# Residual add of a per-sample gathered matrix product in split fp32r

A Trainium2 kernel in raw Bass, and a series of changes to it. Each change is traced through the code, then its result is given.

For each of 8 samples the kernel adds `T[itok - 1] @ x` to `x`, as 32 units of 128 output rows, handled in 16 pairs. Each operand is split into a high and a low fp32r part with `RADIX` 4096; the tensor engine forms `same` (high times high plus low times low) and `diff` (product of the differences), and `x - (diff - 4097 * same)` is the result. The scalar engine cuts the high parts, copies `xH` to PSUM and seeds `diff` with the scaled `same`; Pool and the vector engine make the low and difference parts, and the vector engine also transposes T in 32×32 blocks and writes `out_sb`. The sync engine loads T and most of x and stores nearly all results, and the scalar queue does the rest. All engines run fixed instruction lists, ordered across engines by counting semaphores, with slots of x, T and `out_sb` reused only after such waits.

## The reference

~~~python
import numpy as np
import jax
import jax.numpy as jnp
def _softmax(x, axis=-1):
    return jax.nn.softmax(x, axis=axis)
def _gelu(x):
    return jax.nn.gelu(x, approximate=True)
def _silu(x):
    return jax.nn.silu(x)
def _sigmoid(x):
    return jax.nn.sigmoid(x)
def _layernorm(x, axis=-1, eps=1e-05):
    m = jnp.mean(x, axis=axis, keepdims=True)
    v = jnp.var(x, axis=axis, keepdims=True)
    return (x - m) / jnp.sqrt(v + eps)
def _scatter_add(tgt, idx, src, axis=0):
    return tgt.at[idx].add(src)
def _segment_sum(src, seg, n):
    return jax.ops.segment_sum(src, seg, n)
kernel_name = 'mk_cond_resid_d1_seqx_r2_a8e0ed'
def setup_inputs(seed: int=0):
    np.random.seed(seed)
    _w = jnp.asarray
    def _rec_inputs():
        import jax
        import jax.numpy as jnp
        _rk = jax.random.key(seed)
        x = -0.0001546 + 1 * jax.random.normal(jax.random.fold_in(_rk, 1), (8, 512, 512), jnp.float32)
        _lenS = 512 - jax.random.randint(jax.random.fold_in(_rk, 7), (8,), 0, max(1, 512 // 4) + 1, jnp.int32)
        _lenS2 = 512 - jax.random.randint(jax.random.fold_in(_rk, 8), (8,), 0, max(1, 512 // 4) + 1, jnp.int32)
        itok_B_1_98 = jax.random.randint(jax.random.fold_in(_rk, 11), (8,), 1, 99, jnp.int32)
        return (x, itok_B_1_98)
    x, itok_B_1_98 = _rec_inputs()
    def _L0_cond_setup():
        import jax, jax.numpy as jnp
        import numpy as np
        B = 128
        D = 512
        K = 100
        key = jax.random.key(seed)
        kx, kt, ks = jax.random.split(key, 3)
        x = jax.random.normal(kx, (B, D, D), dtype=jnp.float32)
        T = jax.random.normal(kt, (K, D, D), dtype=jnp.float32)
        fwd_steps = jax.random.randint(ks, (B,), 1, K + 1, dtype=jnp.int64)
        return {'x': x, 'fwd_steps': fwd_steps, 'T': T}
    _L0_cond_all = _L0_cond_setup()
    _L0_cond_in = {k: v for k, v in _L0_cond_all.items() if k in ('T',)}
    del _L0_cond_all
    return {'x': x, 'itok_B_1_98': itok_B_1_98, 'L0_cond_T': _L0_cond_in['T']}
def reference(x, itok_B_1_98, L0_cond_T):
    import jax
    import jax.numpy as jnp
    def _L0_cond_ref(x, fwd_steps, T):
        import jax, jax.numpy as jnp
        import numpy as np
        B = 128
        D = 512
        K = 100
        Tb = T[fwd_steps - 1]
        return jnp.einsum('bij,bjk->bik', Tb, x)
    x = x + _L0_cond_ref(x, itok_B_1_98, L0_cond_T)
    return x
_drawn_inputs = setup_inputs
def setup_inputs(seed=0):
    import zlib
    import numpy as np
    out = dict(_drawn_inputs(seed))
    spreads = {}
    factors = {}
    for name, (base, spread) in spreads.items():
        noise = np.random.default_rng([zlib.crc32(name.encode()), seed]).standard_normal(out[name].shape)
        drawn = base * np.exp(spread * noise) if base else spread * noise
        out[name] = jnp.asarray(drawn.astype(out[name].dtype))
    for name, factor in factors.items():
        out[name] = (out[name] * factor).astype(out[name].dtype)
    return out
~~~

## The kernel

This version passes the check below.

~~~python
import concourse.bass as bass
from concourse import mybir
from contextlib import ExitStack
def cond_resid(nc, x, itok, T, out):
    fp32 = mybir.dt.float32
    fp32r = mybir.dt.float32r
    ALU = mybir.AluOpType
    COPY = mybir.ActivationFunctionType.Copy
    B, D, _ = x.shape
    K = T.shape[0]
    P = 128
    N = D // P
    Q = 32
    G = P // Q
    UNITS = B * N
    PAIRS = UNITS // 2
    X_SLOTS, T_SLOTS, X_SETS, T_SETS, OUT_SLOTS = 4, 2, 3, 4, 2
    RADIX = 4096.0
    LEAN = 1.0 - 0.5 / RADIX
    WARM = 6
    x_part = x.rearrange("b (g u c) k -> b g c u k", g=G, c=Q)
    out_part = out.rearrange("b (g u c) k -> b g c u k", g=G, c=Q)
    T_part = T.rearrange("t (m n q) (g c) -> t g q m n c", n=N, q=Q, g=G)
    itok_row = itok.rearrange("(a b) -> a b", a=1)
    ctx = ExitStack()
    with ctx:
        sb = lambda name, shape, dt: ctx.enter_context(nc.sbuf_tensor(name, shape, dt))
        ps = lambda name, shape: ctx.enter_context(nc.psum_tensor(name, shape, fp32))
        sem = lambda name: ctx.enter_context(nc.semaphore(name))
        x_sb = [sb(f"x_sb{s}", [P, N, D], fp32) for s in range(X_SLOTS)]
        first_T = sb("first_T", [P, G, P], fp32)
        T_sb = [sb(f"T_sb{s}", [P, G, N, P], fp32) for s in range(T_SLOTS)]
        xH = [sb(f"xH{s}", [P, N, D], fp32r) for s in range(X_SETS)]
        xL = [sb(f"xL{s}", [P, N, D], fp32r) for s in range(X_SETS)]
        xD = [sb(f"xD{s}", [P, N, D], fp32r) for s in range(X_SETS)]
        TH_r = [sb(f"TH_r{s}", [P, 2, N, P], fp32r) for s in range(T_SETS)]
        TL = [sb(f"TL{s}", [P, 2, N, P], fp32r) for s in range(T_SETS)]
        TD_r = [sb(f"TD_r{s}", [P, 2, N, P], fp32r) for s in range(T_SETS)]
        out_sb = [sb(f"out_sb{s}", [P, N, D], fp32) for s in range(OUT_SLOTS)]
        eye = sb("eye", [P, P], fp32)
        turned = ps("turned", [P, 2, N, P])
        xH_copy = ps("xH_copy", [P, 2, D])
        same = [ps(f"same{i}", [P, D]) for i in range(2)]
        diff = [ps(f"diff{i}", [P, D]) for i in range(2)]
        eye_step = sem("eye_step")
        x_loaded = [sem(f"x_loaded{s}") for s in range(X_SLOTS)]
        first_T_loaded = sem("first_T_loaded")
        T_loaded = [sem(f"T_loaded{s}") for s in range(T_SLOTS)]
        turned_ready = sem("turned_ready")
        TH_ready = sem("TH_ready")
        TL_ready = sem("TL_ready")
        TD_ready = sem("TD_ready")
        xH_ready = sem("xH_ready")
        xH_copied = sem("xH_copied")
        first_xL_ready = [sem(f"first_xL_ready{n}") for n in range(N)]
        xL_ready = sem("xL_ready")
        xD_ready = sem("xD_ready")
        same_ready = sem("same_ready")
        seeded = sem("seeded")
        diff_ready = sem("diff_ready")
        sum_ready = sem("sum_ready")
        stored = [sem(f"stored{s}") for s in range(OUT_SLOTS)]
        last_stored = sem("last_stored")
        block = ctx.enter_context(nc.Block())
        def T_pairs(k):
            return [p for p in ([1, 2] if k == 0 else [k + 2]) if p < PAIRS]
        def x_halves(k):
            return [h for h in ([2, 3] if k == 0 else [k + 3]) if h < 2 * B]
        def half(tiles, h):
            return tiles[h // 2 % X_SETS][:, 2 * (h % 2):2 * (h % 2) + 2]
        def load_x(eng, b, g):
            s = b % X_SLOTS
            eng.dma_start(x_sb[s][g * Q:(g + 1) * Q], x_part[b, g]).then_inc(x_loaded[s], 16)
        def store(eng, b, g, tiles, done):
            eng.dma_start(out_part[b, g, :, tiles], out_sb[b % OUT_SLOTS][g * Q:(g + 1) * Q, tiles]).then_inc(done, 16)
        @block.sync
        def _(sp):
            def matrix(b):
                t = sp.value_load(itok_row[0:1, bass.ds(b, 1)]) - 1
                t = t + (t < 0) * K
                t = t * (t > 0)
                t = t + (t > K - 1) * (K - 1 - t)
                return sp.snap(t, min_val=0, max_val=K - 1)
            def load_T(t, b, g):
                sp.dma_start(T_sb[b % T_SLOTS][g * Q:(g + 1) * Q],
                             T_part[bass.ds(t, 1), g].rearrange("a q m n c -> (a q) m n c")
                             ).then_inc(T_loaded[b % T_SLOTS], 16)
            t = matrix(0)
            for g in range(G):
                sp.dma_start(first_T[g * Q:(g + 1) * Q],
                             T_part[bass.ds(t, 1), g, :, :, 0].rearrange("a q m c -> (a q) m c")
                             ).then_inc(first_T_loaded, 16)
            for g in range(G):
                load_T(t, 0, g)
            for g in range(G):
                load_x(sp, 1, g)
            t = matrix(1)
            for g in range(G):
                load_T(t, 1, g)
            for b in range(2, X_SLOTS):
                for g in range(G):
                    load_x(sp, b, g)
            for b in range(B):
                if b + T_SLOTS < B:
                    t = matrix(b + T_SLOTS)
                    sp.wait_ge(turned_ready, (b + 1) * N)
                    for g in range(G):
                        load_T(t, b + T_SLOTS, g)
                if b < B - 1:
                    sp.wait_ge(sum_ready, (b + 1) * N)
                    for g in range(G):
                        store(sp, b, g, slice(0, N), stored[b % OUT_SLOTS])
                    if b + X_SLOTS < B:
                        for g in range(G):
                            load_x(sp, b + X_SLOTS, g)
            sp.wait_ge(sum_ready, UNITS - 1)
            for g in range(G):
                store(sp, B - 1, g, slice(0, N - 1), last_stored)
            sp.wait_ge(sum_ready, UNITS)
            for g in range(G // 2):
                store(sp, B - 1, g, slice(N - 1, N), last_stored)
            sp.wait_ge(last_stored, 16 * 2 * G)
            for s in range(OUT_SLOTS):
                sp.wait_ge(stored[s], 16 * G * ((B - 2 - s) // OUT_SLOTS + 1))
        @block.scalar
        def _(act):
            def cut_x(b, u):
                act.wait_ge(x_loaded[b % X_SLOTS], 16 * G)
                nc.scalar.activation(xH[0][:, u], x_sb[0][:, u], COPY, scale=LEAN).then_inc(xH_ready, 1)
            def cut_x_half(h):
                b = h // 2
                act.wait_ge(x_loaded[b % X_SLOTS], 16 * G * (b // X_SLOTS + 1))
                if b >= X_SETS:
                    act.wait_ge(same_ready, (b - X_SETS + 1) * N)
                i = 2 * (h % 2)
                nc.scalar.activation(half(xH, h), x_sb[b % X_SLOTS][:, i:i + 2], COPY, scale=LEAN).then_inc(xH_ready, 2)
            def copy_xH_half(h):
                act.wait_ge(xH_ready, 2 * h + 2)
                if h > 2:
                    act.wait_ge(xD_ready, 2 * h)
                nc.scalar.activation(xH_copy[:], half(xH, h).bitcast(fp32), COPY).then_inc(xH_copied, 2)
            def cut_T(U):
                act.wait_ge(turned_ready, U + 1)
                nc.scalar.activation(TH_r[U // 2][:, U % 2], turned[:, U % 2], COPY, scale=LEAN / RADIX).then_inc(TH_ready, 1)
            def cut_T_pair(p):
                act.wait_ge(turned_ready, 2 * p + 2)
                if p >= T_SETS:
                    act.wait_ge(same_ready, 2 * (p - T_SETS) + 2)
                    act.wait_ge(TD_ready, 2 * (p - T_SETS) + 2)
                nc.scalar.activation(TH_r[p % T_SETS][:], turned[:], COPY, scale=LEAN / RADIX).then_inc(TH_ready, 2)
            def seed(U):
                act.wait_ge(same_ready, U + 1)
                if U >= 2:
                    act.wait_ge(sum_ready, U - 1)
                nc.scalar.activation(diff[U % 2][:], same[U % 2][:], COPY, scale=-(RADIX + 1.0)).then_inc(seeded, 1)
            for g in range(G):
                load_x(act, 0, g)
            cut_x(0, 0)
            cut_x(0, 1)
            cut_T(0)
            cut_x(0, 2)
            cut_x(0, 3)
            cut_T(1)
            for k in range(PAIRS):
                seed(2 * k)
                for p in T_pairs(k)[:1]:
                    cut_T_pair(p)
                for h in x_halves(k)[:1]:
                    cut_x_half(h)
                seed(2 * k + 1)
                for h in x_halves(k)[:1]:
                    copy_xH_half(h)
                for p in T_pairs(k)[1:]:
                    cut_T_pair(p)
                for h in x_halves(k)[1:]:
                    cut_x_half(h)
                    copy_xH_half(h)
            act.wait_ge(sum_ready, UNITS)
            for g in range(G // 2, G):
                store(act, B - 1, g, slice(N - 1, N), last_stored)
        @block.gpsimd
        def _(pool):
            nc.gpsimd.memset(eye[:], 0.0).then_inc(eye_step, 1)
            pool.wait_ge(eye_step, 1)
            nc.gpsimd.affine_select(out=eye[:], in_=eye[:], compare_op=ALU.not_equal, fill=1.0,
                                    base=0, pattern=[[-1, P]], channel_multiplier=1).then_inc(eye_step, 1)
            def first_xL(u):
                pool.wait_ge(xH_ready, u + 1)
                nc.gpsimd.tensor_tensor(xL[0][:, u], x_sb[0][:, u], xH[0][:, u].bitcast(fp32), ALU.subtract
                                        ).then_inc(first_xL_ready[u], 1)
            def cut_x_half(h):
                b, i = h // 2, 2 * (h % 2)
                pool.wait_ge(xH_ready, 2 * h + 2)
                nc.gpsimd.tensor_tensor(half(xL, h), x_sb[b % X_SLOTS][:, i:i + 2], half(xH, h).bitcast(fp32),
                                        ALU.subtract).then_inc(xL_ready, 2)
            def cut_T(U):
                pool.wait_ge(TL_ready, U + 1)
                nc.gpsimd.tensor_tensor(TD_r[U // 2][:, U % 2], TH_r[U // 2][:, U % 2].bitcast(fp32),
                                        TL[U // 2][:, U % 2].bitcast(fp32), ALU.subtract).then_inc(TD_ready, 1)
            def cut_T_pair(p):
                s = p % T_SETS
                pool.wait_ge(TL_ready, 2 * p + 2)
                if p >= T_SETS:
                    pool.wait_ge(diff_ready, 2 * (p - T_SETS) + 2)
                nc.gpsimd.tensor_tensor(TD_r[s][:], TH_r[s][:].bitcast(fp32), TL[s][:].bitcast(fp32), ALU.subtract
                                        ).then_inc(TD_ready, 2)
            for u in (0, 2, 3):
                first_xL(u)
            cut_T(0)
            cut_T(1)
            for k in range(PAIRS):
                for h in x_halves(k)[:1]:
                    cut_x_half(h)
                for p in T_pairs(k)[:1]:
                    cut_T_pair(p)
                for h in x_halves(k)[1:]:
                    cut_x_half(h)
                for p in T_pairs(k)[1:]:
                    cut_T_pair(p)
        @block.vector
        def _(dve):
            def first_xL(u):
                dve.wait_ge(xH_ready, u + 1)
                nc.vector.tensor_tensor(xL[0][:, u], x_sb[0][:, u], xH[0][:, u].bitcast(fp32), ALU.subtract
                                        ).then_inc(first_xL_ready[u], 1)
            def first_xD(u):
                dve.wait_ge(first_xL_ready[u], 1)
                nc.vector.scalar_tensor_tensor(xD[0][:, u], xL[0][:, u].bitcast(fp32), -RADIX,
                                               xH[0][:, u].bitcast(fp32), ALU.mult, ALU.add).then_inc(xD_ready, 1)
            def cut_x_half(h):
                dve.wait_ge(xL_ready, 2 * h - N + 2)
                dve.wait_ge(xH_copied, 2 * h - N + 2)
                if h // 2 >= X_SETS:
                    dve.wait_ge(diff_ready, (h // 2 - X_SETS + 1) * N)
                nc.vector.scalar_tensor_tensor(half(xD, h), half(xL, h).bitcast(fp32), -RADIX, xH_copy[:],
                                               ALU.mult, ALU.add).then_inc(xD_ready, 2)
            def turn(U):
                b, n = U // N, U % N
                if U == 0:
                    dve.wait_ge(first_T_loaded, 16 * G)
                    rows = first_T[:]
                else:
                    dve.wait_ge(T_loaded[b % T_SLOTS], 16 * G * (b // T_SLOTS + 1))
                    rows = T_sb[b % T_SLOTS][:, :, n]
                if U >= 2:
                    dve.wait_ge(TL_ready, U - 1)
                nc.vector.transpose(turned[:, U % 2].rearrange("p u (m q) -> p m u q", q=Q),
                                    rows.rearrange("p m (u c) -> p m u c", c=Q)).then_inc(turned_ready, 1)
            def cut_T(U):
                dve.wait_ge(TH_ready, U + 1)
                nc.vector.scalar_tensor_tensor(TL[U // 2][:, U % 2], TH_r[U // 2][:, U % 2].bitcast(fp32), -RADIX,
                                               turned[:, U % 2], ALU.mult, ALU.add).then_inc(TL_ready, 1)
            def cut_T_pair(p):
                s = p % T_SETS
                dve.wait_ge(TH_ready, 2 * p + 2)
                nc.vector.scalar_tensor_tensor(TL[s][:], TH_r[s][:].bitcast(fp32), -RADIX, turned[:],
                                               ALU.mult, ALU.add).then_inc(TL_ready, 2)
            def sum_up(U):
                b, n = U // N, U % N
                dve.wait_ge(diff_ready, U + 1)
                if n == 0 and b >= OUT_SLOTS:
                    dve.wait_ge(stored[b % OUT_SLOTS], 16 * G * (b // OUT_SLOTS))
                nc.vector.tensor_tensor(out_sb[b % OUT_SLOTS][:, n], x_sb[b % X_SLOTS][:, n], diff[U % 2][:],
                                        ALU.subtract).then_inc(sum_ready, 1)
            turn(0)
            first_xL(1)
            cut_T(0)
            first_xD(1)
            first_xD(0)
            turn(1)
            cut_T(1)
            first_xD(2)
            first_xD(3)
            for k in range(PAIRS):
                for p in T_pairs(k)[:1]:
                    turn(2 * p)
                    turn(2 * p + 1)
                if k:
                    sum_up(2 * k - 1)
                for p in T_pairs(k)[:1]:
                    cut_T_pair(p)
                sum_up(2 * k)
                for h in x_halves(k)[:1]:
                    cut_x_half(h)
                for p in T_pairs(k)[1:]:
                    turn(2 * p)
                    turn(2 * p + 1)
                    cut_T_pair(p)
                for h in x_halves(k)[1:]:
                    cut_x_half(h)
            sum_up(UNITS - 1)
        @block.tensor
        def _(pe):
            def warm_up():
                for i in range(2):
                    for j in range(N):
                        nc.tensor.matmul(diff[i][:, j * P:(j + 1) * P], eye[:], eye[:], start=(j == 0), stop=(j == N - 1))
                for _ in range(WARM):
                    nc.tensor.matmul(same[1][:, 0:P], eye[:], eye[:], start=True, stop=True)
            def multiply_same(U):
                b, n = U // N, U % N
                p, i, s = U // 2 % T_SETS, U % 2, b % X_SETS
                if U >= 2:
                    pe.wait_ge(seeded, U - 1)
                pe.wait_ge(TH_ready, U + 1)
                for j in range(N):
                    if n == 0:
                        pe.wait_ge(xH_ready, b * N + j + 1)
                    nc.tensor.matmul(same[U % 2][:], TH_r[p][:, i, j], xH[s][:, j], start=(j == 0), stop=False)
                pe.wait_ge(TL_ready, U + 1)
                for j in range(N):
                    if n == 0 and b == 0:
                        pe.wait_ge(first_xL_ready[j], 1)
                    elif n == 0:
                        pe.wait_ge(xL_ready, (b - 1) * N + j + 1)
                    done = nc.tensor.matmul(same[U % 2][:], TL[p][:, i, j], xL[s][:, j], start=False, stop=(j == N - 1))
                done.then_inc(same_ready, 1)
            def multiply_diff(U):
                b, n = U // N, U % N
                p, i, s = U // 2 % T_SETS, U % 2, b % X_SETS
                pe.wait_ge(seeded, U + 1)
                pe.wait_ge(TD_ready, U + 1)
                for j in range(N):
                    if n == 0:
                        pe.wait_ge(xD_ready, max(2, b * N + j + 1))
                    done = nc.tensor.matmul(diff[U % 2][:], TD_r[p][:, i, j], xD[s][:, j], start=False,
                                            stop=(j == N - 1), skip_group_check=True)
                done.then_inc(diff_ready, 1)
            pe.wait_ge(eye_step, 2)
            warm_up()
            for U in range(UNITS):
                multiply_same(U)
                if U:
                    multiply_diff(U - 1)
            multiply_diff(UNITS - 1)
def kernel(x, itok_B_1_98, L0_cond_T):
    import numpy as np
    import concourse.bacc as bacc
    from concourse.bass_utils import run_bass_kernel_spmd
    nc = bacc.Bacc("TRN2", target_bir_lowering=False, num_devices=1)
    arrays, args = {}, []
    for name, a in (("x", x), ("itok", itok_B_1_98), ("T", L0_cond_T)):
        arrays[name] = np.ascontiguousarray(a)
        args.append(nc.dram_tensor(name, arrays[name].shape, mybir.dt.from_np(arrays[name].dtype),
                                   kind="ExternalInput").ap())
    out = nc.dram_tensor("out", arrays["x"].shape, mybir.dt.float32, kind="ExternalOutput").ap()
    cond_resid(nc, *args, out)
    return run_bass_kernel_spmd(nc, [arrays], core_ids=[0]).results[0]["out"]
~~~

## The check

Each version is built for the chip and then run in the instruction-level simulator with its race detector on. The run must end, and the outputs must be finite and agree with the reference within bounds. A version can fail by a data race (a PSUM bank conflict among them), a semaphore race, a deadlock, NaN or inf, wrong values, a read of memory that it has not written, or a refusal by the build. The simulator fills memory that was never written with NaN and refuses most reads of bytes that still belong to an earlier tile.

## Change 1, to the kernel above

~~~diff
--- before.py
+++ after.py
@@ -17,7 +17,7 @@
     X_SLOTS, T_SLOTS, X_SETS, T_SETS, OUT_SLOTS = 4, 2, 3, 4, 2
     RADIX = 4096.0
     LEAN = 1.0 - 0.5 / RADIX
-    WARM = 6
+    WARM = 14
     x_part = x.rearrange("b (g u c) k -> b g c u k", g=G, c=Q)
     out_part = out.rearrange("b (g u c) k -> b g c u k", g=G, c=Q)
     T_part = T.rearrange("t (m n q) (g c) -> t g q m n c", n=N, q=Q, g=G)
@@ -36,6 +36,7 @@
         TH_r = [sb(f"TH_r{s}", [P, 2, N, P], fp32r) for s in range(T_SETS)]
         TL = [sb(f"TL{s}", [P, 2, N, P], fp32r) for s in range(T_SETS)]
         TD_r = [sb(f"TD_r{s}", [P, 2, N, P], fp32r) for s in range(T_SETS)]
+        rest = [sb(f"rest{i}", [P, D], fp32) for i in range(2)]
         out_sb = [sb(f"out_sb{s}", [P, N, D], fp32) for s in range(OUT_SLOTS)]
         eye = sb("eye", [P, P], fp32)
         turned = ps("turned", [P, 2, N, P])
@@ -56,7 +57,7 @@
         xL_ready = sem("xL_ready")
         xD_ready = sem("xD_ready")
         same_ready = sem("same_ready")
-        seeded = sem("seeded")
+        rest_ready = sem("rest_ready")
         diff_ready = sem("diff_ready")
         sum_ready = sem("sum_ready")
         stored = [sem(f"stored{s}") for s in range(OUT_SLOTS)]
@@ -148,11 +149,6 @@
                     act.wait_ge(same_ready, 2 * (p - T_SETS) + 2)
                     act.wait_ge(TD_ready, 2 * (p - T_SETS) + 2)
                 nc.scalar.activation(TH_r[p % T_SETS][:], turned[:], COPY, scale=LEAN / RADIX).then_inc(TH_ready, 2)
-            def seed(U):
-                act.wait_ge(same_ready, U + 1)
-                if U >= 2:
-                    act.wait_ge(sum_ready, U - 1)
-                nc.scalar.activation(diff[U % 2][:], same[U % 2][:], COPY, scale=-(RADIX + 1.0)).then_inc(seeded, 1)
             for g in range(G):
                 load_x(act, 0, g)
             cut_x(0, 0)
@@ -162,12 +158,10 @@
             cut_x(0, 3)
             cut_T(1)
             for k in range(PAIRS):
-                seed(2 * k)
                 for p in T_pairs(k)[:1]:
                     cut_T_pair(p)
                 for h in x_halves(k)[:1]:
                     cut_x_half(h)
-                seed(2 * k + 1)
                 for h in x_halves(k)[:1]:
                     copy_xH_half(h)
                 for p in T_pairs(k)[1:]:
@@ -259,7 +253,7 @@
                 b, n = U // N, U % N
                 dve.wait_ge(diff_ready, U + 1)
                 if n == 0 and b >= OUT_SLOTS:
-                    dve.wait_ge(stored[b % OUT_SLOTS], 16 * G * (b // OUT_SLOTS))
+                    dve.wait_ge(stored[b % OUT_SLOTS], 16 * (b // OUT_SLOTS))
                 nc.vector.tensor_tensor(out_sb[b % OUT_SLOTS][:, n], x_sb[b % X_SLOTS][:, n], diff[U % 2][:],
                                         ALU.subtract).then_inc(sum_ready, 1)
             turn(0)
@@ -280,28 +274,23 @@
                 for p in T_pairs(k)[:1]:
                     cut_T_pair(p)
                 sum_up(2 * k)
-                for h in x_halves(k)[:1]:
+                for h in x_halves(k):
                     cut_x_half(h)
                 for p in T_pairs(k)[1:]:
                     turn(2 * p)
                     turn(2 * p + 1)
                     cut_T_pair(p)
-                for h in x_halves(k)[1:]:
-                    cut_x_half(h)
             sum_up(UNITS - 1)
         @block.tensor
         def _(pe):
             def warm_up():
-                for i in range(2):
-                    for j in range(N):
-                        nc.tensor.matmul(diff[i][:, j * P:(j + 1) * P], eye[:], eye[:], start=(j == 0), stop=(j == N - 1))
                 for _ in range(WARM):
                     nc.tensor.matmul(same[1][:, 0:P], eye[:], eye[:], start=True, stop=True)
             def multiply_same(U):
                 b, n = U // N, U % N
                 p, i, s = U // 2 % T_SETS, U % 2, b % X_SETS
                 if U >= 2:
-                    pe.wait_ge(seeded, U - 1)
+                    pe.wait_ge(sum_ready, U - 1)
                 pe.wait_ge(TH_ready, U + 1)
                 for j in range(N):
                     if n == 0:
@@ -318,21 +307,18 @@
             def multiply_diff(U):
                 b, n = U // N, U % N
                 p, i, s = U // 2 % T_SETS, U % 2, b % X_SETS
-                pe.wait_ge(seeded, U + 1)
                 pe.wait_ge(TD_ready, U + 1)
                 for j in range(N):
                     if n == 0:
                         pe.wait_ge(xD_ready, max(2, b * N + j + 1))
-                    done = nc.tensor.matmul(diff[U % 2][:], TD_r[p][:, i, j], xD[s][:, j], start=False,
-                                            stop=(j == N - 1), skip_group_check=True)
+                    done = nc.tensor.matmul(diff[U % 2][:], TD_r[p][:, i, j], xD[s][:, j], start=(j == 0),
+                                            stop=(j == N - 1))
                 done.then_inc(diff_ready, 1)
             pe.wait_ge(eye_step, 2)
             warm_up()
             for U in range(UNITS):
                 multiply_same(U)
-                if U:
-                    multiply_diff(U - 1)
-            multiply_diff(UNITS - 1)
+                multiply_diff(U)
 def kernel(x, itok_B_1_98, L0_cond_T):
     import numpy as np
     import concourse.bacc as bacc
~~~

The change removes `seed`, starts the `diff` accumulation afresh, runs `multiply_diff(U)` after `multiply_same(U)`, shortens the `stored` wait, and moves the vector engine's second `cut_x_half` ahead of `turn`. Two things are to be checked: whether the `same` product still reaches `out_sb` with its factor, and whether `cut_x_half(3)` gets its `xH_copied` count without needing the `turn` calls now behind it.

With `seed` deleted, `out_sb` is formed from `x_sb[b % X_SLOTS][:, n]` and `diff[U % 2][:]`, and `diff` begins with `start=(j == 0)`, so it holds `TD_r` times `xD` alone. The term of 4097 times `same` is lost and the values are wrong. That needs a run that ends. The `stored` wait, cut from 64 to 16, first executes in `sum_up(8)`, at k = 4.

At k = 0, `x_halves(0)` is [2, 3] and `T_pairs(0)` is [1, 2]. The vector engine's `cut_x_half(3)` first waits for `xL_ready` 2 * 3 - 4 + 2 = 4; Pool's `cut_x_half(2)` gave 2. Pool's `cut_x_half(3)` waits for `xH_ready` 8; the scalar engine gave 4 from `cut_x` and 2 from `cut_x_half(2)`. Its `cut_x_half(3)`, and the `copy_xH_half(3)` that would bring `xH_copied` to 4, follow `cut_T_pair(2)`, which waits for `turned_ready` 6. `turn(0)` to `turn(3)` gave 4, and `turn(4)` and `turn(5)` stand behind the vector engine's `cut_x_half(3)`. The circle closes.

Verdict: it deadlocks.

Result: the version deadlocked.

~~~text
DeadlockException: Deadlock detected!
simulate(): machine quiescent with 5 timeline(s) still parked — deadlock:
  Core 0: PL waits for ACT, ACT waits for DVE, DVE waits for PL.
  Core 0: PL is stuck at I-693 (EventSemaphore, just before kernel.py:188): xH_ready (Sem112) is 6 and must be >= 8. ACT I-545 (Activation, kernel.py:137) would add 2, but comes 3 instructions after I-542, where ACT is stuck; 12 more instructions would add to it.
  Core 0: ACT is stuck at I-542 (EventSemaphore, just before kernel.py:151): turned_ready (Sem108) is 4 and must be >= 6. DVE I-797 (StreamTranspose, kernel.py:241) would add 1, but comes 3 instructions after I-793, where DVE is stuck; 27 more instructions would add to it.
[cut]
~~~

## Change 2, to the kernel above

~~~diff
--- before.py
+++ after.py
@@ -17,7 +17,7 @@
     X_SLOTS, T_SLOTS, X_SETS, T_SETS, OUT_SLOTS = 4, 2, 3, 4, 2
     RADIX = 4096.0
     LEAN = 1.0 - 0.5 / RADIX
-    WARM = 6
+    WARM = 14
     x_part = x.rearrange("b (g u c) k -> b g c u k", g=G, c=Q)
     out_part = out.rearrange("b (g u c) k -> b g c u k", g=G, c=Q)
     T_part = T.rearrange("t (m n q) (g c) -> t g q m n c", n=N, q=Q, g=G)
@@ -36,6 +36,7 @@
         TH_r = [sb(f"TH_r{s}", [P, 2, N, P], fp32r) for s in range(T_SETS)]
         TL = [sb(f"TL{s}", [P, 2, N, P], fp32r) for s in range(T_SETS)]
         TD_r = [sb(f"TD_r{s}", [P, 2, N, P], fp32r) for s in range(T_SETS)]
+        rest = [sb(f"rest{i}", [P, D], fp32) for i in range(2)]
         out_sb = [sb(f"out_sb{s}", [P, N, D], fp32) for s in range(OUT_SLOTS)]
         eye = sb("eye", [P, P], fp32)
         turned = ps("turned", [P, 2, N, P])
@@ -56,7 +57,7 @@
         xL_ready = sem("xL_ready")
         xD_ready = sem("xD_ready")
         same_ready = sem("same_ready")
-        seeded = sem("seeded")
+        rest_ready = sem("rest_ready")
         diff_ready = sem("diff_ready")
         sum_ready = sem("sum_ready")
         stored = [sem(f"stored{s}") for s in range(OUT_SLOTS)]
@@ -148,11 +149,6 @@
                     act.wait_ge(same_ready, 2 * (p - T_SETS) + 2)
                     act.wait_ge(TD_ready, 2 * (p - T_SETS) + 2)
                 nc.scalar.activation(TH_r[p % T_SETS][:], turned[:], COPY, scale=LEAN / RADIX).then_inc(TH_ready, 2)
-            def seed(U):
-                act.wait_ge(same_ready, U + 1)
-                if U >= 2:
-                    act.wait_ge(sum_ready, U - 1)
-                nc.scalar.activation(diff[U % 2][:], same[U % 2][:], COPY, scale=-(RADIX + 1.0)).then_inc(seeded, 1)
             for g in range(G):
                 load_x(act, 0, g)
             cut_x(0, 0)
@@ -162,12 +158,10 @@
             cut_x(0, 3)
             cut_T(1)
             for k in range(PAIRS):
-                seed(2 * k)
                 for p in T_pairs(k)[:1]:
                     cut_T_pair(p)
                 for h in x_halves(k)[:1]:
                     cut_x_half(h)
-                seed(2 * k + 1)
                 for h in x_halves(k)[:1]:
                     copy_xH_half(h)
                 for p in T_pairs(k)[1:]:
@@ -258,10 +252,13 @@
             def sum_up(U):
                 b, n = U // N, U % N
                 dve.wait_ge(diff_ready, U + 1)
+                nc.vector.tensor_tensor(rest[U % 2][:], x_sb[b % X_SLOTS][:, n], diff[U % 2][:], ALU.subtract
+                                        ).then_inc(rest_ready, 1)
                 if n == 0 and b >= OUT_SLOTS:
                     dve.wait_ge(stored[b % OUT_SLOTS], 16 * G * (b // OUT_SLOTS))
-                nc.vector.tensor_tensor(out_sb[b % OUT_SLOTS][:, n], x_sb[b % X_SLOTS][:, n], diff[U % 2][:],
-                                        ALU.subtract).then_inc(sum_ready, 1)
+                dve.wait_ge(rest_ready, U + 1)
+                nc.vector.scalar_tensor_tensor(out_sb[b % OUT_SLOTS][:, n], same[U % 2][:], RADIX + 1.0, rest[U % 2][:],
+                                               ALU.mult, ALU.add).then_inc(sum_ready, 1)
             turn(0)
             first_xL(1)
             cut_T(0)
@@ -292,16 +289,13 @@
         @block.tensor
         def _(pe):
             def warm_up():
-                for i in range(2):
-                    for j in range(N):
-                        nc.tensor.matmul(diff[i][:, j * P:(j + 1) * P], eye[:], eye[:], start=(j == 0), stop=(j == N - 1))
                 for _ in range(WARM):
                     nc.tensor.matmul(same[1][:, 0:P], eye[:], eye[:], start=True, stop=True)
             def multiply_same(U):
                 b, n = U // N, U % N
                 p, i, s = U // 2 % T_SETS, U % 2, b % X_SETS
                 if U >= 2:
-                    pe.wait_ge(seeded, U - 1)
+                    pe.wait_ge(sum_ready, U - 1)
                 pe.wait_ge(TH_ready, U + 1)
                 for j in range(N):
                     if n == 0:
@@ -318,21 +312,18 @@
             def multiply_diff(U):
                 b, n = U // N, U % N
                 p, i, s = U // 2 % T_SETS, U % 2, b % X_SETS
-                pe.wait_ge(seeded, U + 1)
                 pe.wait_ge(TD_ready, U + 1)
                 for j in range(N):
                     if n == 0:
                         pe.wait_ge(xD_ready, max(2, b * N + j + 1))
-                    done = nc.tensor.matmul(diff[U % 2][:], TD_r[p][:, i, j], xD[s][:, j], start=False,
-                                            stop=(j == N - 1), skip_group_check=True)
+                    done = nc.tensor.matmul(diff[U % 2][:], TD_r[p][:, i, j], xD[s][:, j], start=(j == 0),
+                                            stop=(j == N - 1))
                 done.then_inc(diff_ready, 1)
             pe.wait_ge(eye_step, 2)
             warm_up()
             for U in range(UNITS):
                 multiply_same(U)
-                if U:
-                    multiply_diff(U - 1)
-            multiply_diff(UNITS - 1)
+                multiply_diff(U)
 def kernel(x, itok_B_1_98, L0_cond_T):
     import numpy as np
     import concourse.bacc as bacc
~~~

The change drops `seed`, starts `diff` with its own first matmul, and lets `sum_up` add the scaled `same` through a new buffer `rest`. Two things are to be checked: whether the `sum_ready` wait in `multiply_same` keeps `same[U % 2]` and `diff[U % 2]` intact until `sum_up` has read both, and whether `rest[U % 2]` is complete before the second instruction of `sum_up` reads it.

`sum_up(U)` waits for `diff_ready` U + 1, raised by the last matmul of `multiply_diff(U)`, which follows all of `multiply_same(U)`. The Trainium skill, "TensorE: Matmul & The Clock Gate", states that matmuls start and end in program order, so both sums are whole. `sum_ready` rises on the second instruction, the reader of `same[U % 2]`, which stands behind the `rest_ready` wait for the first, the reader of `diff[U % 2]`. The next writers, at unit U + 2, wait for `sum_ready` U + 1, so both reads are over. `same` and `diff` tiles fill one 2 KiB bank each, so `start=(j == 0)` clears no other sum.

`sum_up` runs for U = 0 to 31 in order, one `rest_ready` increment each, so U + 1 means that `rest[U % 2]` is written. `sum_up(U + 2)` rewrites it after `diff_ready` U + 3, itself behind `sum_ready` U + 1.

`multiply_diff(0)` now precedes `multiply_same(1)`; `max(2, b * N + j + 1)` still holds its first matmul until `first_xD(1)` and `first_xD(0)` have both counted.

Verdict: it passes the check.

Result: the version passed the check.

## Change 3, to the kernel above

~~~diff
--- before.py
+++ after.py
@@ -259,7 +259,7 @@
                 b, n = U // N, U % N
                 dve.wait_ge(diff_ready, U + 1)
                 if n == 0 and b >= OUT_SLOTS:
-                    dve.wait_ge(stored[b % OUT_SLOTS], 16 * G * (b // OUT_SLOTS))
+                    dve.wait_ge(stored[b % OUT_SLOTS], 16 * (b // OUT_SLOTS))
                 nc.vector.tensor_tensor(out_sb[b % OUT_SLOTS][:, n], x_sb[b % X_SLOTS][:, n], diff[U % 2][:],
                                         ALU.subtract).then_inc(sum_ready, 1)
             turn(0)
@@ -280,7 +280,7 @@
                 for p in T_pairs(k)[:1]:
                     cut_T_pair(p)
                 sum_up(2 * k)
-                for h in x_halves(k)[:1]:
+                for h in x_halves(k):
                     cut_x_half(h)
                 for p in T_pairs(k)[1:]:
                     turn(2 * p)
@@ -322,7 +322,7 @@
                 pe.wait_ge(TD_ready, U + 1)
                 for j in range(N):
                     if n == 0:
-                        pe.wait_ge(xD_ready, max(2, b * N + j + 1))
+                        pe.wait_ge(xD_ready, b * N + j + 1)
                     done = nc.tensor.matmul(diff[U % 2][:], TD_r[p][:, i, j], xD[s][:, j], start=False,
                                             stop=(j == N - 1), skip_group_check=True)
                 done.then_inc(diff_ready, 1)
~~~

The change lowers the `stored` count in `sum_up`, runs both vector-engine `cut_x_half` calls before the second pair's `turn`, and drops the floor of 2 from the `xD_ready` wait. Two things are to be checked: whether every store of an `out_sb` slot has finished before `sum_up` rewrites it, and whether `cut_x_half(3)` gets its `xH_copied` count without needing the `turn` calls now behind it.

Sync issues four stores for each sample before the last, each adding 16 to `stored[b % OUT_SLOTS]`, 64 in all. The new wait at b = 2 asks for 16. The Trainium skill, "DMA: Bandwidth & Descriptors", states that a partial count does not tell which bytes have moved, so `sum_up(8)` may overwrite rows that a store still reads. This is a fault, but `sum_up(8)` runs at k = 4.

At k = 0, `x_halves(0)` is [2, 3], so the vector engine runs `cut_x_half(2)`, `cut_x_half(3)`, then `turn(4)` and `turn(5)`, and the untouched `x_halves(k)[1:]` loop issues `cut_x_half(3)` once more after them. `cut_x_half(3)` waits for `xL_ready` 4 before `xH_copied` 4; Pool's `cut_x_half(2)` gave `xL_ready` 2. Pool's `cut_x_half(3)` waits for `xH_ready` 8, which stands at 6 after four `cut_x` calls and one half. The scalar engine's `cut_x_half(3)` and `copy_xH_half(3)` come after `cut_T_pair(2)`, whose `act.wait_ge(turned_ready, 2 * p + 2)` asks for 6. Four turns have run; the fifth and sixth are behind the vector engine's `cut_x_half(3)`. Vector waits for Pool, Pool for scalar, scalar for vector, and the circle stops here, ahead of the store fault.

Verdict: it deadlocks.

Result: the version deadlocked.

~~~text
DeadlockException: Deadlock detected!
simulate(): machine quiescent with 5 timeline(s) still parked — deadlock:
  Core 0: DVE waits for PL, PL waits for ACT, ACT waits for DVE.
  Core 0: DVE is stuck at I-887 (EventSemaphore, just before kernel.py:235): xL_ready (Sem118) is 2 and must be >= 4. PL I-788 (TensorTensor, kernel.py:194) would add 2, but comes 1 instruction after I-787, where PL is stuck; 12 more instructions would add to it.
  Core 0: PL is stuck at I-787 (EventSemaphore, just before kernel.py:194): xH_ready (Sem112) is 6 and must be >= 8. ACT I-549 (Activation, kernel.py:136) would add 2, but comes 3 instructions after I-546, where ACT is stuck; 12 more instructions would add to it.
[cut]
~~~
